# A change to a kernel

A Trainium2 kernel in raw Bass. Each change is traced through the code before it is run; then its result is given, and at the end why.

## The inputs

The reference program's inputs, by name, type and shape:

~~~text
x: float32 [16, 128, 256]
ctx_1024: float32 [16, 128, 256]
L0_xattn_w_q: float32 [256, 256]
L0_xattn_w_kv: float32 [256, 32]
L0_xattn_w_concat: float32 [256, 256]
L0_ffn_attn_nw: float32 [256]
L0_ffn_attn_nb: float32 [256]
L0_ffn_wg: float32 [256, 8]
L0_ffn_inter_w: float32 [8, 256, 1024]
L0_ffn_inter_b: float32 [8, 1024]
L0_ffn_output_w: float32 [8, 1024, 256]
L0_ffn_output_b: float32 [8, 256]
L0_ffn_res_inter_w: float32 [256, 1024]
L0_ffn_res_inter_b: float32 [1024]
L0_ffn_res_output_w: float32 [1024, 256]
L0_ffn_res_output_b: float32 [256]
L0_ffn_res_coef: float32 [256, 2]
~~~

## The kernel

This version passes the check below. Parts that the changes do not touch are left out, as marked.

~~~python
import concourse.bass as bass
from concourse import mybir
from contextlib import ExitStack
def xattn_moe_ffn_kernel(nc, x, ctx, w_q, w_kv, w_c, nw, nb, wg, inter_w, inter_b, output_w, output_b,
                         res_inter_w, res_inter_b, res_output_w, res_output_b, res_coef, out):
    f32 = mybir.dt.float32
    bf16 = mybir.dt.bfloat16
    u32 = mybir.dt.uint32
    ALU = mybir.AluOpType
    ACT = mybir.ActivationFunctionType
    AX = mybir.AxisListType.X
    P = 128
    NBATCH, L, D = x.shape
    S = NBATCH * L
    DH = w_kv.shape[1] // 2
    NH = D // DH
    E, _, F = inter_w.shape
    KC = D // P
    FC = F // P
    T = 2
    UT = T * P
    U = S // UT
    CAP = -(-S // E)
# ... lines 24 to 31 stand in the diff
    HG = NH // 4
    C2 = FC // 2
    NAO = 3
    NPS = 8
    SETS = 4
    SCALE = float(DH) ** -0.5
    ROW = D + 2
    R_RES, R_NW, R_NB = E * FC, E * FC + FC, E * FC + FC + KC
    NVEC = R_NB + KC
# ... lines 41 to 69 stand in the diff
        for b in range(T):
            add(own + 1.9 * (4 * b + 3 + 2) + 0.4, "o", u, b)
        add(own + 19.0, "oT", u)
# ... lines 73 to 96 stand in the diff
            for q in range(4):
# ... lines 98 to 104 stand in the diff
            return stack.enter_context(nc.sbuf_tensor(name, shape, dt))
        ident = sb("ident", [P, P], f32)
        tri = sb("tri", [P, P], bf16)
        ones = sb("ones", [P, P], bf16)
        past = sb("past", [P, NBATCH], f32)
        tokid = sb("tokid", [P, NBATCH], f32)
        desc = sb("desc", [P, T, E], f32)
        zrow = sb("zrow", [P, 2 * T, ROW], f32)
        mhalf = sb("mhalf", [P, T, 2], f32)
        vrow = sb("vrow", [NVEC, P], f32)
        vecT = sb("vecT", [P, NVEC], f32)
        resb = sb("resb", [P, D], f32)
        rbias = sb("rbias", [P, D], f32)
        xs = sb("xs", [P, NBATCH, D], f32)
        stats = sb("stats", [P, NBATCH, 6], f32)
        mv1 = sb("mv1", [P, NBATCH, 2], f32)
        va1 = sb("va1", [P, NBATCH], f32)
        rs1 = sb("rs1", [P, NBATCH], f32)
# ... lines 123 to 130 left out
        ao = sb("ao", [P, NAO, KC, UT], f32)
        h = sb("h", [P, 2, FC, UT], f32)
        yrow = sb("yrow", [P, 2, T, D], f32)
        ytmp = sb("ytmp", [P, T, D], f32)
        w1r = sb("w1r", [P, KC, F], f32)
        w2r = sb("w2r", [P, FC, D], f32)
        w1e = [sb(f"w1e{i}", [P, KC, F], f32) for i in range(2)]
        w2e = [sb(f"w2e{i}", [P, FC, D], f32) for i in range(2)]
        wg_raw = sb("wg_raw", [P, KC, NG], f32)
# ... lines 140 to 142 left out
        gkey = sb("gkey", [P, T, E], f32)
        gkm = sb("gkm", [P, T], f32)
        onehot = sb("onehot", [P, T, E], bf16)
        running = sb("running", [P, NBATCH + 1, E], bf16)
# ... lines 147 to 149 left out
        gloc = sb("gloc", [P, T, E], f32)
# ... lines 151 to 153 left out
        gs1 = sb("gs1", [P, T], f32)
        gw = sb("gw", [P, T], f32)
        att = ex.enter_context(ExitStack())
        ctxs = sb("ctxs", [P, 2, T, D], f32, att)
# ... lines 158 to 175 stand in the diff
        o_rows = sb("o_rows", [P, T, D], f32, att)
        oT_s = sb("oT", [P, KC, UT], f32, att)
        att.close()
        w1e += [sb(f"w1e{i}", [P, KC, F], f32) for i in range(2, SETS)]
        w2e += [sb(f"w2e{i}", [P, FC, D], f32) for i in range(2, SETS)]
        drow = sb("drow", [P, E, T, ROW], f32)
        rowid = sb("rowid", [P, E, T], u32)
        outb = sb("outb", [P, E, D], f32)
        def weights(n):
            return (w1r, w2r) if n < U else (w1e[(n - U) % SETS], w2e[(n - U) % SETS])
        def two(a):
            return a[:, :].rearrange("p (k t) -> p k t", k=KC)
        mbank = [ex.enter_context(nc.psum_tensor(f"mbank{i}", [P, 512], f32)) for i in range(2)]
        sbank = [ex.enter_context(nc.psum_tensor(f"sbank{i}", [P, 512], f32)) for i in range(2)]
        ubank = [ex.enter_context(nc.psum_tensor(f"ubank{i}", [P, 2, UT], f32)) for i in range(2)]
        pbank = [ex.enter_context(nc.psum_tensor(f"pbank{i}", [P, NH, 32], f32)) for i in range(2)]
        sems = {}
        def sem(name):
            if name not in sems:
                sems[name] = ex.enter_context(nc.semaphore(name))
            return sems[name]
        RING = {"m": mbank, "s": sbank, "u": ubank, "p": pbank}
        FREED = {
            "vec": ("vec_ready", lambda: 1),
            "ctxT": ("ctx_copied", lambda u: u + 1), "xT": ("x_copied", lambda u: u + 1),
            "q": ("q_resid", lambda u: u + 1), "kv": ("kv_copied", lambda u: u + 1),
            "vt": ("v_ready", lambda u: u + 1), "M": ("m_split", lambda u: u + 1),
            "oT": ("oT_copied", lambda u: u + 1), "proj": ("x1_ready", lambda u: u + 1),
            "cT": ("ao_ready", lambda n: n + 1), "lg": ("gate_read", lambda u: u + 1),
            "loc": ("loc_read", lambda u: u + 1), "down": ("down_read", lambda n, t: T * n + t + 1),
            "A": ("a_read", lambda u, g: G * u + g + 1), "B": ("b_exp", lambda u, g: G * u + g + 1),
            "up": ("gelu_done", lambda n, c: 2 * (C2 * n + c + 1)),
# ... lines 208 to 214 stand in the diff
            if kind == "core":
                return [("m", "cT") + k]
            if kind == "ein":
                return [("m", "cT", U + k[0])]
            if kind == "gate":
                return [("m", "lg") + k]
            if kind == "down":
                return [("m", "down") + k[:2]] if k[2] == 0 else []
            if kind in ("A", "B"):
                return [("s", kind) + k]
            if kind == "up":
                return [("u", "up") + k]
            if kind == "PV":
                return [("p", "PV", k[0], k[1] // HG)] if k[1] % HG == 0 else []
            return []
        place, before_it, held = {}, {}, {ring: [] for ring in RING}
        for step in plan:
            for ring, *key in uses(*step):
                key, line = tuple(key), held[ring]
                place[key] = RING[ring][len(line) % 2]
                before_it[key] = line[-2] if len(line) >= 2 else None
                line.append(key)
        block = ex.enter_context(nc.Block())
        @block.sync
        def _(sp):
            def small():
                sp.dma_start(xs[:, 0:T, :], x_v[0]).then_inc(sem("x_in0"), 16)
                sp.dma_start(ctxs[:, 0, :, :], ctx_v[0]).then_inc(sem("ctx_in0"), 16)
                sp.wait_ge(sem("wkv_zero"), 1)
                for part in range(2):
# ... lines 245 to 280 stand in the diff
                    sp.wait_ge(sem("down_done"), T * (U + e - SETS + 1))
                w1, w2 = weights(U + e if e >= 0 else 0)
                src1 = res_inter_w if e < 0 else inter_w[e]
                src2 = res_output_w if e < 0 else output_w[e]
                came = sem("wr_in" if e < 0 else f"we_in{e % SETS}")
                sp.dma_start(w1[:, :, :], src1.rearrange("(k p) f -> p k f", p=P)).then_inc(came, 16)
# ... lines 287 to 314 stand in the diff
                        sp.wait_ge(sem(f"disp_in{r}"), 16 * T * U // 2)
                sp.dma_start(drow[:, e, :, :], disp[e * CAP:(e + 1) * CAP, :].rearrange("(t p) d -> p t d", p=P))\
                  .then_inc(sem(f"drow_in{e}"), 16)
                sp.dma_start(outb[:, e, :], output_b[e].partition_broadcast(P)).then_inc(sem(f"outb_in{e}"), 16)
            def down(n, t, q):
                if n < U and q == 3:
                    sp.wait_ge(sem("down_read"), T * n + t + 1)
# ... lines 322 to 328 stand in the diff
                    calls[step[0]](*step[1:])
        @block.gpsimd
        def _(pool):
            done = [0]
            def own(ins):
                done[0] += 1
                ins.then_inc(sem("pool_step"), 1)
                pool.wait_ge(sem("pool_step"), done[0])
            def small():
                own(pool.memset(ident[:, :], 0.0))
                pool.affine_select(out=ident[:, :], in_=ident[:, :], compare_op=ALU.not_equal, fill=1.0, base=0,
                                   pattern=[[-1, P]], channel_multiplier=1).then_inc(sem("ident_ready"), 1)
                own(pool.memset(mhalf[:, :, :], -0.5))
                own(pool.memset(tri[:, :], 1.0))
                pool.affine_select(out=tri[:, :], in_=tri[:, :], compare_op=ALU.is_gt, fill=0.0, base=0,
                                   pattern=[[1, P]], channel_multiplier=-1).then_inc(sem("route_const"), 1)
                pool.memset(ones[:, :], 1.0).then_inc(sem("route_const"), 1)
                pool.memset(running[:, 0, :], 0.0).then_inc(sem("route_const"), 1)
                pool.iota(past[:, :], [[P, NBATCH]], base=E * CAP, channel_multiplier=1,
                          allow_small_or_imprecise_dtypes=True).then_inc(sem("route_const"), 1)
                own(pool.iota(tokid[:, :], [[P, NBATCH]], base=0, channel_multiplier=1,
                              allow_small_or_imprecise_dtypes=True))
                pool.iota(desc[:, :, :], [[0, T], [-1, E]], base=E, channel_multiplier=0,
                          allow_small_or_imprecise_dtypes=True).then_inc(sem("route_const"), 1)
                pool.memset(zrow[:, :, 0:D], 0.0).then_inc(sem("zrow_ready"), 1)
                pool.iota(zrow[:, :, D], [[P, 2 * T]], base=S, channel_multiplier=1,
                          allow_small_or_imprecise_dtypes=True).then_inc(sem("zrow_ready"), 1)
                pool.memset(zrow[:, :, D + 1], 0.0).then_inc(sem("zrow_ready"), 1)
# ... lines 357 to 366 stand in the diff
                                             ALU.subtract, ALU.mult)
# ... lines 368 to 379 stand in the diff
                pool.tensor_tensor(yy[:, c, :], va2[:, c, :], mhalf[:, :, :], ALU.pow).then_inc(sem("ln2_pow"), 1)
            def residual(u):
                c = slice(T * u, T * u + T)
# ... lines 383 to 385 left out
                pool.tensor_copy(core[:, u % 2, :, D], tokid[:, c]).then_inc(sem("tokid_ready"), 1)
                pool.tensor_scalar(oneplus[:, c], yy[:, c, 0], 1.0, None, ALU.add)
                own(pool.tensor_tensor(mrs[:, c], yy[:, c, 0], mv2[:, c, 0], ALU.mult))
                pool.wait_ge(sem("core_ready"), u + 1)
                for i in range(T * u, T * u + T):
                    own(pool.tensor_scalar(xs[:, i, :], xs[:, i, :], oneplus[:, i:i + 1], mrs[:, i:i + 1],
                                           ALU.mult, ALU.subtract))
            def combine(u):
                pool.wait_ge(sem("slot_ready"), u + 1)
                pool.wait_ge(sem("tokid_ready"), u + 1)
                if u == 0:
                    pool.wait_ge(sem("disp_zero"), 16 * (E // 2))
                    pool.wait_ge(sem("resb_in"), 16)
                for t in range(T):
                    i = T * u + t
                    pool.indirect_dma_start(out=disp[:, :], in_=core[:, u % 2, t, :], in_offset=None,
                                            out_offset=bass.IndirectOffsetOnAxis(ap=slot[:, i:i + 1], axis=0))\
                        .then_inc(sem(f"disp_in{u % 2}"), 16)
                for i in range(T * u, T * u + T):
                    own(pool.tensor_scalar(rbias[:, :], resb[:, :], coef0[:, i:i + 1], None, ALU.mult))
                    pool.tensor_tensor(xs[:, i, :], xs[:, i, :], rbias[:, :], ALU.add).then_inc(sem("xs_ready"), 1)
                    pool.wait_ge(sem("xs_ready"), i + 1)
            def down(n, t, q):
                e = n - U
                if e < 0 or q < 3:
                    return
                if e == 0 and t == 0:
                    pool.wait_ge(sem("acc_out"), 16 * (NBATCH + 1))
# ... lines 414 to 420 left out
            def end():
                for t in range(T):
                    pool.wait_ge(sem(f"y_out{t}"), 16 * E)
            calls = {"small": small, "ln1": ln1, "xn": norm_x, "kv": k_parts, "ln2": ln2, "core": residual,
                     "gw": combine, "down": down, "end": end}
            for step in plan:
                if step[0] in calls:
                    calls[step[0]](*step[1:])
        @block.tensor
        def _(pe):
            def claim(*key):
# ... lines 432 to 435 left out
                return place[key]
            def transposes(dst, src, done):
                for kc in range(KC):
                    for t in range(T):
                        o = kc * UT + t * P
                        last = nc.tensor.transpose(dst[:, o:o + P], src[:, t, kc * P:(kc + 1) * P], ident[:, :])
                last.then_inc(sem(done), 1)
            def product(dst, w, v):
                for kc in range(len(w)):
                    last = nc.tensor.matmul(dst, w[kc], v[kc], start=(kc == 0), stop=(kc == len(w) - 1))
# ... lines 446 to 452 stand in the diff
                nc.tensor.transpose(b[:, 0:NVEC], vrow[0:NVEC, :], ident[0:NVEC, 0:NVEC]).then_inc(sem("vec_done"), 1)
            def tr_ctx(u):
                pe.wait_ge(sem("ident_ready"), 1)
                pe.wait_ge(sem(f"ctx_in{u % 2}"), 16 * (u // 2 + 1))
                transposes(claim("ctxT", u), ctxs[:, u % 2, :, :], "ctxT_done")
            def tr_x(u):
                pe.wait_ge(sem("xn_ready"), u + 1)
                transposes(claim("xT", u), xn, "xT_done")
            def kv(u):
                if u == 0:
                    pe.wait_ge(sem("wkv_in"), 32)
                b = claim("kv", u)
                pe.wait_ge(sem("ctx_copied"), u + 1)
# ... lines 466 to 472 stand in the diff
                    last = product(b[:, m * UT:(m + 1) * UT], chunks(wq, slice(m * P, (m + 1) * P)), chunks(xT))
                last.then_inc(sem("q_done"), 1)
            def vt(u):
                b = claim("vt", u)
                pe.wait_ge(sem("kv_copied"), u + 1)
                for t in range(T):
                    last = nc.tensor.transpose(b[:, 32 * t:32 * t + 32], kv32[32:64, t * P:(t + 1) * P],
                                               ident[32:64, 32:64])
                last.then_inc(sem("v_done"), 1)
# ... lines 482 to 488 stand in the diff
                                            kstack[0:KS, r, bs], start=True, stop=True)
                last.then_inc(sem("a_done"), 1)
# ... lines 491 to 501 stand in the diff
                    .then_inc(sem("b_done"), 1)
            def weigh(u, g):
                k, t = G * u + g, g // HG
                if g % HG == 0:
                    claim("PV", u, t)
                b = place["PV", u, t]
                if g == 0:
                    pe.wait_ge(sem("v_ready"), u + 1)
# ... lines 510 to 516 stand in the diff
                pe.wait_ge(sem("o_ready"), T * (u + 1))
                transposes(b, o_rows, "oT_done")
            def proj(u):
# ... lines 520 to 523 left out
                for t in range(T):
                    last = product(b[:, t * D:(t + 1) * D], chunks(oT_s, slice(t * P, (t + 1) * P)), chunks(wc))
                last.then_inc(sem("proj_done"), 1)
            def cT(u):
                b = claim("cT", u)
                pe.wait_ge(sem("core_ready"), u + 1)
                transposes(b, core[:, u % 2, :, 0:D], "cT_done")
# ... lines 531 to 539 left out
            def loc(u):
# ... lines 541 to 544 left out
                for t in range(T):
                    o = b[:, t * E:(t + 1) * E]
# ... lines 547 to 549 left out
            def ein(e):
                b = claim("cT", U + e)
                pe.wait_ge(sem(f"drow_in{e}"), 16)
                transposes(b, drow[:, e, :, 0:D], "cT_done")
            def up(n, c):
                w1 = weights(n)[0]
                if c == 0:
# ... lines 557 to 559 left out
                    if n >= U:
                        e = n - U
                        pe.wait_ge(sem(f"we_in{e % SETS}"), 32 * (e // SETS + 1))
                b = claim("up", n, c)
# ... lines 564 to 567 left out
            def down(n, t, q):
                w2 = weights(n)[1]
                if q == 0:
                    claim("down", n, t)
                    pe.wait_ge(sem("gelu_done"), FC * (n + 1))
                b = place["down", n, t]
                for f in (2 * q, 2 * q + 1):
                    last = nc.tensor.matmul(b[:, 0:D], h[:, n % 2, f, t * P:(t + 1) * P], w2[:, f, :],
# ... lines 576 to 582 stand in the diff
                if step[0] in calls:
                    calls[step[0]](*step[1:])
        @block.scalar
# ... lines 586 to 591 stand in the diff
                    act.wait_ge(sem("kv_done"), u)
                copy(ctxT[:, :, :], two(place["ctxT", u])).then_inc(sem("ctx_copied"), 1)
            def x_copy(u):
                act.wait_ge(sem("xT_done"), u + 1)
                if u >= 1:
                    act.wait_ge(sem("q_done"), u)
                copy(xT[:, :, :], two(place["xT", u])).then_inc(sem("x_copied"), 1)
            def kv_copy(u):
                act.wait_ge(sem("kv_done"), u + 1)
                if u >= 1:
                    act.wait_ge(sem("k_parts"), u)
                    act.wait_ge(sem("v_done"), u)
# ... lines 604 to 616 stand in the diff
                act.wait_ge(sem("b_done"), k + 1)
                if k >= NPS:
                    act.wait_ge(sem("pv_done"), k - NPS + 1)
                nc.scalar.activation(p32[:, k % NPS, :, :], place["B", u, g][:, :].rearrange("p (h t) -> p h t", h=4),
                                     ACT.Exp, scale=SCALE).then_inc(sem("b_exp"), 1)
            def oT(u):
# ... lines 623 to 625 left out
                copy(oT_s[:, :, :], two(place["oT", u])).then_inc(sem("oT_copied"), 1)
            def affine(n):
# ... lines 628 to 630 left out
                if n >= NAO:
                    act.wait_ge(sem("up_done"), C2 * (n - NAO + 1))
                    act.wait_ge(sem("lg_done"), min(n - NAO + 1, U))
                for kc in range(KC):
                    ins = nc.scalar.activation(ao[:, n % NAO, kc, :], place["cT", n][:, kc * UT:(kc + 1) * UT],
                                               ACT.Identity, bias=vecT[:, R_NB + kc:R_NB + kc + 1],
                                               scale=vecT[:, R_NW + kc:R_NW + kc + 1])
                ins.then_inc(sem("ao_ready"), 1)
# ... lines 639 to 643 left out
            def up(n, c):
# ... lines 645 to 647 left out
                    act.wait_ge(sem("down_done"), T * (n - 1))
                for j in range(2):
                    f = 2 * c + j
# ... lines 651 to 657 stand in the diff
                    calls[step[0]](*step[1:])
        @block.vector
        def _(dve):
            V = nc.vector
            done = [0]
            def own(ins):
                done[0] += 1
                ins.then_inc(sem("dve_step"), 1)
                return done[0]
            def after(n):
                dve.wait_ge(sem("dve_step"), n)
            def small():
                V.memset(wkv[:, :, DH:32], 0.0)
                V.memset(wkv[:, :, 32 + DH:64], 0.0).then_inc(sem("wkv_zero"), 1)
                own(V.memset(v32[:, :, :, DH:DH + 1], 1.0))
                own(V.memset(kstack[KS:KS + 2, :, :], 1.0))
            def vectors():
                dve.wait_ge(sem("vec_done"), 1)
                V.tensor_copy(vecT[:, :], place["vec",][:, 0:NVEC]).then_inc(sem("vec_ready"), 1)
            def norm_stats(mv, u):
                for i in range(T * u, T * u + T):
                    n = own(V.bn_stats(stats[:, i, :], xs[:, i, :]))
                after(n)
                for i in range(T * u, T * u + T):
                    n = own(V.bn_aggr(mv[:, i, :], stats[:, i, :]))
                after(n)
            def ln1(u):
                c = slice(T * u, T * u + T)
# ... lines 686 to 712 stand in the diff
                V.scalar_tensor_tensor(out=nmax[:, 1, :], in0=place["M", u][0:T * NH, 0:P], scalar=-1.0,
                                       in1=nmax[:, 0, :], op0=ALU.mult, op1=ALU.subtract).then_inc(sem("m_split"), 1)
            def o(u, b):
                bank = place["PV", u, b]
                dve.wait_ge(sem("pv_done"), G * u + HG * (b + 1))
                if u >= 1 and b == 0:
                    dve.wait_ge(sem("oT_done"), u)
                after(own(V.reciprocal(o_rec[:, b, :], bank[:, :, DH])))
                V.tensor_tensor(o_rows[:, b, :].rearrange("p (h d) -> p h d", d=DH), bank[:, :, 0:DH],
                                o_rec[:, b, :].unsqueeze(2).broadcast_to([P, NH, DH]), ALU.mult)\
                    .then_inc(sem("o_ready"), 1)
            def proj(u):
                c = slice(T * u, T * u + T)
                dve.wait_ge(sem("proj_done"), u + 1)
                V.tensor_tensor(xs[:, c, :], xs[:, c, :], place["proj", u][:, :].rearrange("p (t d) -> p t d", t=T),
                                ALU.add).then_inc(sem("x1_ready"), 1)
            def ln2(u):
# ... lines 730 to 733 left out
                V.tensor_scalar(va2[:, c, 1], mv2[:, c, 1], 1.0 + 1e-12, 1e-17, ALU.mult, ALU.add)\
                    .then_inc(sem("ln2_var"), 1)
            def normed(u):
# ... lines 737 to 739 left out
                for t in range(T):
                    i = T * u + t
                    ins = V.tensor_scalar(core[:, u % 2, t, 0:D], xs[:, i, :], mv2[:, i, 0:1], yy[:, i, 1:2],
                                          ALU.subtract, ALU.mult)
                ins.then_inc(sem("core_ready"), 1)
            def gate(u):
# ... lines 746 to 750 left out
                L3 = place["lg", u][:, 0:T * NG].rearrange("p (t g) -> p t g", t=T)
                d = gd[:, u % 2, :, :]
                own(V.reduce_max(gmax[:, :, 0], L3[:, :, 0:E], AX))
                after(own(V.reduce_max(gmax[:, :, 1], L3[:, :, E:NG], AX)))
                V.tensor_tensor(d[:, :, 0:E], L3[:, :, 0:E], gmax[:, :, 0:1].broadcast_to([P, T, E]), ALU.subtract)
                V.tensor_tensor(d[:, :, E:NG], L3[:, :, E:NG], gmax[:, :, 1:2].broadcast_to([P, T, 2]),
                                ALU.subtract).then_inc(sem("gate_read"), 1)
                dve.wait_ge(sem("gate_read"), u + 1)
                after(own(V.scalar_tensor_tensor(out=gkey[:, :, :], in0=d[:, :, 0:E], scalar=0.0, in1=desc[:, :, :],
                                                 op0=ALU.is_ge, op1=ALU.mult)))
                after(own(V.reduce_max(gkm[:, :], gkey[:, :, :], AX)))
                if u >= 1:
                    dve.wait_ge(sem("loc_done"), u)
                after(own(V.tensor_tensor(onehot[:, :, :], desc[:, :, :],
                                          gkm[:, :].unsqueeze(2).broadcast_to([P, T, E]), ALU.is_equal)))
                i = T * u
                after(own(V.tensor_tensor(running[:, i + 1, :], running[:, i, :], onehot[:, 0, :], ALU.add)))
                V.tensor_tensor(running[:, i + 2, :], running[:, i + 1, :], onehot[:, 1, :], ALU.add)\
                    .then_inc(sem("onehot_ready"), 1)
                after(own(V.tensor_scalar(gbase[:, :], gkm[:, :], -float(CAP), float(E * CAP), ALU.mult, ALU.add)))
                own(V.tensor_tensor(gbase[:, :], gbase[:, :], past[:, i:i + T], ALU.subtract))
            def place_rows(u):
# ... lines 773 to 775 left out
                b = place["loc", u][:, 0:T * E].rearrange("p (t e) -> p t e", t=T)
                V.tensor_tensor(gloc[:, :, :], b, onehot[:, :, :], ALU.mult).then_inc(sem("loc_read"), 1)
                dve.wait_ge(sem("loc_read"), u + 1)
                after(own(V.reduce_sum(gl[:, :], gloc[:, :, :], AX)))
                own(V.tensor_scalar(gkeep[:, u % 2, :], gl[:, :], float(CAP), None, ALU.is_lt))
                after(own(V.tensor_tensor(gs0[:, :], gbase[:, :], gl[:, :], ALU.add)))
                after(own(V.tensor_tensor(gs1[:, :], gs0[:, :], gkeep[:, u % 2, :], ALU.mult)))
                own(V.tensor_tensor(slot[:, i:i + T], gs1[:, :], past[:, i:i + T], ALU.add))
            def gate_weight(u):
                i = T * u
                dve.wait_ge(sem("gate_exp"), u + 1)
                own(V.reduce_sum(gsum[:, :, 0], ge[:, :, 0:E], AX))
                after(own(V.reduce_sum(gsum[:, :, 1], ge[:, :, E:NG], AX)))
                after(own(V.reciprocal(grec[:, :, :], gsum[:, :, :])))
                own(V.tensor_tensor(coef0[:, i:i + T], ge[:, :, E], grec[:, :, 1], ALU.mult))
                n = own(V.tensor_tensor(gw[:, :], ge[:, :, E + 1], grec[:, :, 1], ALU.mult))
                V.tensor_tensor(gs0[:, :], grec[:, :, 0], gkeep[:, u % 2, :], ALU.mult).then_inc(sem("ge_read"), 1)
                after(n)
                dve.wait_ge(sem("ge_read"), u + 1)
                V.tensor_tensor(core[:, u % 2, :, D + 1], gw[:, :], gs0[:, :], ALU.mult).then_inc(sem("slot_ready"), 1)
            def rowids(e):
                dve.wait_ge(sem(f"drow_in{e}"), 16)
                V.tensor_copy(rowid[:, e, :], drow[:, e, :, D]).then_inc(sem("rowid_ready"), 1)
            def down(n, t, q):
# ... lines 800 to 802 left out
                b = place["down", n, t][:, 0:D]
                if n < U:
                    i = T * n + t
                    dve.wait_ge(sem("xs_ready"), i + 1)
                    V.scalar_tensor_tensor(out=xs[:, i, :], in0=b, scalar=coef0[:, i:i + 1], in1=xs[:, i, :],
                                           op0=ALU.mult, op1=ALU.add).then_inc(sem("down_read"), 1)
                else:
                    e = n - U
                    if t == 0:
                        dve.wait_ge(sem(f"outb_in{e}"), 16)
                    V.tensor_tensor(ytmp[:, t, :], b, outb[:, e, :], ALU.add).then_inc(sem("down_read"), 1)
                    dve.wait_ge(sem("down_read"), T * n + t + 1)
                    if e >= 2:
# ... lines 816 to 822 stand in the diff
                if step[0] in calls:
                    calls[step[0]](*step[1:])
_INS = ['x', 'ctx_1024', 'L0_xattn_w_q', 'L0_xattn_w_kv', 'L0_xattn_w_concat', 'L0_ffn_attn_nw', 'L0_ffn_attn_nb',
        'L0_ffn_wg', 'L0_ffn_inter_w', 'L0_ffn_inter_b', 'L0_ffn_output_w', 'L0_ffn_output_b', 'L0_ffn_res_inter_w',
        'L0_ffn_res_inter_b', 'L0_ffn_res_output_w', 'L0_ffn_res_output_b', 'L0_ffn_res_coef']
def kernel(**inputs):
# ... lines 829 to 834 left out
    for name in _INS:
        a = _np.ascontiguousarray(inputs[name])
        arrays[f"in_{name}"] = a
        args.append(nc.dram_tensor(f"in_{name}", a.shape, _mybir.dt.from_np(a.dtype), kind="ExternalInput").ap())
    nb, l, d = inputs['x'].shape
    args.append(nc.dram_tensor("out_rows", (nb * l + 512, d), _mybir.dt.float32, kind="ExternalOutput").ap())
# ... lines 841 to 843 left out
~~~

## The check

Each version is built for the chip and then run in the instruction-level simulator with its race detector on. The run must end, and the outputs must be finite and agree with the reference within bounds. A version can fail by a data race, a semaphore race, a deadlock, NaN or inf, wrong values, a read of memory that it has not written, or a refusal by the build. The simulator fills memory that was never written with NaN and refuses most reads of bytes that still belong to an earlier tile. The race detector takes semaphore waits and drains, with what follows from them, as order. Queue order serves between TensorE's matmuls and transposes, except in the row-tile case below; on another engine it does not order a compute instruction's write after an earlier compute instruction's read, whatever the distance. It also counts as data races, when nothing orders them, two engines on one PSUM bank and 32-partition quadrant, reads included; two matmuls from different row tiles of one tiling mode into one bank and quadrant; and two Pool instructions in which different Q7 cores both read or both write the same 16 partitions, the cores being counted from each operand's start partition. A wait on an engine's compute instruction covers its earlier compute instructions. Most reads of SBUF or PSUM bytes last written under another tensor's name are refused, padding included.

## Change 1, to the kernel above

~~~diff
--- before.py
+++ after.py
@@ -24,8 +24,6 @@
     assert CAP == UT and L == P and KC == 2
     N = U + E
     REP = 6
-    QPART = (0, 0, 0, 1, 1, 2)
-    KPART = (0, 1, 2, 0, 1, 0)
     KS = REP * DH
     NG = E + 2
     G = 4 * T
@@ -41,29 +39,35 @@
     x_v = x.rearrange("(u t) p d -> u p t d", t=T)
     ctx_v = ctx.rearrange("(u t) p d -> u p t d", t=T)
     out_v = out.rearrange("(b p) d -> b p d", p=P)
-    dram_q = nc.dram_tensor("dram_q", [2, 3, D, UT], bf16).ap()
+    dram_q = nc.dram_tensor("dram_q", [2, REP, P, KC * UT], bf16).ap()
+    dram_k = nc.dram_tensor("dram_k", [2, REP, DH, UT], bf16).ap()
     disp = nc.dram_tensor("dispatched", [E * CAP + S, ROW], f32).ap()
     PERIOD = 32.0
+    OWN = [0.0, 15.0, 36.0, 64.0]
+    while len(OWN) < U + 2:
+        OWN.append(OWN[-1] + PERIOD)
     steps = []
     def add(time, *step):
         steps.append((time, len(steps), step))
     add(-200, "small")
+    add(-60, "late")
+    add(-33, "vec")
     for u in range(U):
-        own = PERIOD * u
-        front = own - 2 * PERIOD if u != 1 else -30.0 - 24.0
-        if u >= 1:
-            add(front - PERIOD - 4, "load", u)
-        add(front + 10, "ln1", u)
-        add(front + 11, "xn", u)
-        add(front + 23.0, "ctxT", u)
-        add(front + 23.4, "xT", u)
-        add(front + 23.8, "kv", u)
-        add(front + 24.8, "q", u)
-        add(front + 27.0, "vt", u)
-        add(front + 28.5, "stack", u)
+        own = OWN[u]
+        if u >= 2:
+            add(own - 76, "load", u)
+        add(own - 54, "ln1", u)
+        add(own - 53, "xn", u)
+        add(own - 41.0, "ctxT", u)
+        add(own - 40.6, "xT", u)
+        add(own - 40.2, "kv", u)
+        add(own - 38.5, "q", u)
+        add(own - 37.0, "qrest", u)
+        add(own - 36.4, "vt", u)
+        add(max(own - 35.5, OWN[u - 2] + 14.6 if u >= 2 else -100), "stack", u)
         for g, phase in enumerate((16.0, 16.1, 18.0, 18.1, 19.8, 21.0, 21.5, 22.0)):
-            add(own - PERIOD + phase, "A", u, g)
-        add(own - PERIOD + 26.1, "M", u)
+            add(own - 32.0 + phase, "A", u, g)
+        add(own - 7.1, "M", u)
         for g in range(G):
             add(own + 1.9 * g, "B", u, g)
             add(own + 1.9 * (g + 2) + 0.3, "PV", u, g)
@@ -73,24 +77,24 @@
         add(own + 20.0, "proj", u)
         add(own + 20.4, "ln2", u)
         add(own + 25.0, "core", u)
-        add(own + 27.0, "gate", u)
+        add(own + 26.5, "gate", u)
         add(own + 31.0, "loc", u)
         add(own + PERIOD + 15.0 if u + 1 < U else own + 31.1, "gw", u)
-        mlp = own + PERIOD
         for c, phase in enumerate((17.6, 19.1, 20.9, 27.1)):
-            add(mlp + phase, "up", u, c)
-        mlp += PERIOD
+            add(OWN[u + 1] + phase, "up", u, c)
         for t in range(T):
             for q in range(4):
-                add(mlp + 1.9 * (4 * t + q) + 0.6, "down", u, t, q)
-    add(-180, "wload", -1)
-    add(2 * PERIOD, "wload", 0)
-    add(3 * PERIOD, "wload", 1)
-    add(U * PERIOD + 0.1, "wload", 2)
-    add(U * PERIOD + 0.2, "wload", 3)
+                add(OWN[u + 1] + PERIOD + 1.9 * (4 * t + q) + 0.6, "down", u, t, q)
+    for b in range(E // 2):
+        add((-30.0, -29.0, -0.5, -0.4)[b], "zero", b)
+    add(0.5, "wload", -1)
+    add(OWN[3] + 16.0, "wload", 0)
+    add(OWN[4] + 16.0, "wload", 1)
+    add(OWN[U - 1] + 31.3, "wload", 2)
+    add(OWN[U - 1] + 31.4, "wload", 3)
     for e in range(E):
-        own = (U + 1) * PERIOD + 16.0 * (e + 1)
-        add((U + 1) * PERIOD + 8.3 if e == 0 else own - 8.0, "ein", e)
+        own = OWN[U + 1] + 16.0 * (e + 1)
+        add(OWN[U + 1] + 8.3 if e == 0 else own - 8.0, "ein", e)
         for c, phase in enumerate((0.0, 4.0, 8.0, 12.0)):
             add(own + phase, "up", U + e, c)
         for t in range(T):
@@ -98,7 +102,7 @@
                 add(own + 16.0 + 1.0 + 8.0 * t + 0.1 * q, "down", U + e, t, q)
         if e + SETS < E:
             add(own + 16.0 + 12.5, "wload", e + SETS)
-    add((U + E + 4) * PERIOD, "end")
+    add(1e6, "end")
     plan = [step for _, _, step in sorted(steps)]
     with ExitStack() as ex:
         def sb(name, shape, dt, stack=ex):
@@ -158,18 +162,19 @@
         xn = sb("xn", [P, T, D], f32, att)
         ctxT = sb("ctxT", [P, KC, UT], f32, att)
         xT = sb("xT", [P, KC, UT], f32, att)
+        wq_raw = sb("wq_raw", [P, KC, D], f32, att)
         wq = sb("wq", [P, KC, D], f32, att)
         wkv = sb("wkv", [P, KC, 64], f32, att)
         wc = sb("wc", [P, KC, D], f32, att)
         qres = sb("qres", [P, KC, UT], f32, att)
-        qpart = sb("qpart", [P, 3, KC, UT], bf16, att)
+        qpart = sb("qpart", [P, 2, 3, KC, UT], bf16, att)
         kv32 = sb("kv32", [64, UT], f32, att)
         kres = sb("kres", [DH, UT], f32, att)
-        kpart = sb("kpart", [DH, 3, UT], bf16, att)
-        v32 = sb("v32", [P, 2, T, DH + 1], f32, att)
+        kpart = sb("kpart", [DH, 2, REP, UT], bf16, att)
+        v32 = sb("v32", [P, 3, T, DH + 1], f32, att)
         qstack = sb("qstack", [KS + 2, 2, NH, UT], bf16, att)
         kstack = sb("kstack", [KS + 2, 2, UT], bf16, att)
-        smax = sb("smax", [P, T * NH], f32, att)
+        smax = sb("smax", [P, NH, T], f32, att)
         nmax = sb("nmax", [T * NH, 2, P], bf16, att)
         p32 = sb("p32", [P, NPS, 4, P], f32, att)
         o_rec = sb("o_rec", [P, T, NH], f32, att)
@@ -208,7 +213,7 @@
             "PV": ("o_ready", lambda u, b: T * u + b + 1),
         }
         def uses(kind, *k):
-            if kind == "small":
+            if kind == "vec":
                 return [("m", "vec")]
             if kind in ("ctxT", "xT", "q", "kv", "vt", "M", "oT", "proj", "loc"):
                 return [("m", kind) + k]
@@ -245,36 +250,34 @@
                     sp.dma_start(wkv[:, :, 32 * part:32 * part + DH],
                                  w_kv[:, part * DH:(part + 1) * DH].rearrange("(k p) n -> p k n", p=P))\
                       .then_inc(sem("wkv_in"), 16)
-                sp.dma_start(wq[:, :, :], w_q.rearrange("(k p) n -> p k n", p=P)).then_inc(sem("wq_in"), 16)
+                sp.dma_start(wq_raw[:, :, :], w_q.rearrange("(k p) n -> p k n", p=P)).then_inc(sem("wq_in"), 16)
                 sp.dma_start(xs[:, T:2 * T, :], x_v[1]).then_inc(sem("x_in1"), 16)
                 sp.dma_start(ctxs[:, 1, :, :], ctx_v[1]).then_inc(sem("ctx_in1"), 16)
+            def late():
                 sp.dma_start(vrow[0:R_RES, :], inter_b.rearrange("e (c p) -> (e c) p", p=P)).then_inc(sem("vec_in"), 16)
                 sp.dma_start(vrow[R_RES:R_NW, :], res_inter_b.rearrange("(c p) -> c p", p=P))\
                   .then_inc(sem("vec_in"), 16)
                 sp.dma_start(vrow[R_NW:R_NB, :], nw.rearrange("(c p) -> c p", p=P)).then_inc(sem("vec_in"), 16)
                 sp.dma_start(vrow[R_NB:NVEC, :], nb.rearrange("(c p) -> c p", p=P)).then_inc(sem("vec_in"), 16)
-            def late():
                 sp.dma_start(wc[:, :, :], w_c.rearrange("(k p) n -> p k n", p=P)).then_inc(sem("wc_in"), 16)
                 sp.dma_start(wg_raw[:, :, 0:E], wg.rearrange("(k p) n -> p k n", p=P)).then_inc(sem("wg_in"), 16)
                 sp.dma_start(wg_raw[:, :, E:NG], res_coef.rearrange("(k p) n -> p k n", p=P))\
                   .then_inc(sem("wg_in"), 16)
                 sp.dma_start(resb[:, :], res_output_b.partition_broadcast(P)).then_inc(sem("resb_in"), 16)
-                sp.wait_ge(sem("zrow_ready"), 3)
-                for b in range(E // 2):
-                    sp.dma_start(disp[b * 2 * CAP:(b + 1) * 2 * CAP, :].rearrange("(t p) d -> p t d", p=P),
-                                 zrow[:, :, :]).then_inc(sem("disp_zero"), 16)
-                sp.dma_start(out[S:S + 2 * CAP, :].rearrange("(t p) d -> p t d", p=P), zrow[:, :, 0:D])\
-                  .then_inc(sem("acc_out"), 16)
+            def zero(b):
+                if b == 0:
+                    sp.wait_ge(sem("zrow_ready"), 3)
+                sp.dma_start(disp[b * 2 * CAP:(b + 1) * 2 * CAP, :].rearrange("(t p) d -> p t d", p=P),
+                             zrow[:, :, :]).then_inc(sem("disp_zero"), 16)
+                if b + 1 == E // 2:
+                    sp.dma_start(out[S:S + 2 * CAP, :].rearrange("(t p) d -> p t d", p=P), zrow[:, :, 0:D])\
+                      .then_inc(sem("acc_out"), 16)
             def load(u):
-                if u == 1:
-                    return
                 sp.wait_ge(sem("ln1_var"), u - 1)
                 sp.dma_start(xs[:, T * u:T * u + T, :], x_v[u]).then_inc(sem(f"x_in{u % 2}"), 16)
                 sp.wait_ge(sem("ctxT_done"), u - 1)
                 sp.dma_start(ctxs[:, u % 2, :, :], ctx_v[u]).then_inc(sem(f"ctx_in{u % 2}"), 16)
             def wload(e):
-                if e < 0:
-                    late()
                 if e == 2:
                     sp.wait_ge(sem("x1_ready"), U)
                 if e >= SETS:
@@ -287,28 +290,28 @@
                 sp.dma_start(w2[:, :, :], src2.rearrange("(c p) d -> p c d", p=P)).then_inc(came, 16)
             def stack(u):
                 r = u % 2
-                sp.wait_ge(sem("q_parts"), u + 1)
-                if u >= 2:
-                    sp.wait_ge(sem(f"stack_in{r}"), 12 * 16 * (u // 2))
-                sp.dma_start(dram_q[r].rearrange("a (m p) t -> p a m t", p=P), qpart[:, :, :, :])\
-                  .then_inc(sem("q_spill"), 16)
                 sp.wait_ge(sem("k_parts"), u + 1)
                 if u >= 2:
+                    sp.wait_ge(sem(f"stack_in{r}"), 2 * 16 * (u // 2))
+                sp.dma_start(dram_k[r].rearrange("a d t -> d a t"), kpart[:, r, :, :]).then_inc(sem(f"k_spill{r}"), 16)
+                sp.wait_ge(sem("q_parts"), u + 1)
+                row = 0
+                for parts in (3, 2, 1):
+                    sp.dma_start(dram_q[r, row:row + parts].rearrange("a p c -> p a c"),
+                                 qpart[:, r, 0:parts, :, :].rearrange("p a m t -> p a (m t)")).then_inc(sem(f"q_spill{r}"), 16)
+                    row += parts
+                if u >= 2:
                     sp.wait_ge(sem("b_done"), G * (u - 1))
-                for i, part in enumerate(KPART):
-                    sp.dma_start(kstack[i * DH:(i + 1) * DH, r, :], kpart[:, part, :])\
-                      .then_inc(sem(f"stack_in{r}"), 16)
-                sp.wait_ge(sem("q_spill"), 16 * (u + 1))
-                for i, part in enumerate(QPART):
-                    sp.dma_start(qstack[i * DH:(i + 1) * DH, r, :, :],
-                                 dram_q[r, part].rearrange("(h d) t -> d h t", d=DH))\
-                      .then_inc(sem(f"stack_in{r}"), 16)
+                sp.wait_ge(sem(f"k_spill{r}"), 16 * (u // 2 + 1))
+                sp.dma_start(kstack[0:KS, r, :], dram_k[r].rearrange("a d t -> (a d) t")).then_inc(sem(f"stack_in{r}"), 16)
+                sp.wait_ge(sem(f"q_spill{r}"), 3 * 16 * (u // 2 + 1))
+                sp.dma_start(qstack[0:KS, r, :, :].rearrange("r h t -> r (h t)"),
+                             dram_q[r].rearrange("a (d h) c -> (a d) (h c)", d=DH)).then_inc(sem(f"stack_in{r}"), 16)
             def maxima(u):
                 sp.wait_ge(sem("m_split"), u + 1)
-                for b in range(T):
-                    for part in range(2):
-                        sp.dma_start(qstack[KS + part:KS + part + 1, u % 2, :, b * P:(b + 1) * P],
-                                     nmax[b * NH:(b + 1) * NH, part, :]).then_inc(sem(f"m_in{u % 2}"), 16)
+                for part in range(2):
+                    sp.dma_start(qstack[KS + part:KS + part + 1, u % 2, :, :].rearrange("o h (b p) -> o (h b) p", p=P),
+                                 nmax[:, part, :]).then_inc(sem(f"m_in{u % 2}"), 16)
             def expert_in(e):
                 if e == 0:
                     for r in range(2):
@@ -322,7 +325,7 @@
                     sp.dma_start(out_v[T * n + t], xs[:, T * n + t, :]).then_inc(sem("acc_out"), 16)
             def end():
                 sp.wait_ge(sem("acc_out"), 16 * (NBATCH + 1))
-            calls = {"small": small, "load": load, "wload": wload, "stack": stack, "M": maxima, "ein": expert_in,
+            calls = {"small": small, "late": late, "zero": zero, "load": load, "wload": wload, "stack": stack, "M": maxima, "ein": expert_in,
                      "down": down, "end": end}
             for step in plan:
                 if step[0] in calls:
@@ -357,10 +360,12 @@
             def ln1(u):
                 c = slice(T * u, T * u + T)
                 pool.wait_ge(sem("ln1_var"), u + 1)
-                own(pool.tensor_tensor(rs1[:, c], va1[:, c], mhalf[:, :, 0], ALU.pow))
+                pool.tensor_tensor(rs1[:, c], va1[:, c], mhalf[:, :, 0], ALU.pow).then_inc(sem("ln1_rs"), 1)
+                pool.wait_ge(sem("ln1_rs"), u + 1)
             def norm_x(u):
-                if u >= 1:
-                    pool.wait_ge(sem("xT_done"), u)
+                if u == 0:
+                    return
+                pool.wait_ge(sem("xT_done"), u)
                 for t in range(T):
                     i = T * u + t
                     ins = pool.tensor_scalar(xn[:, t, :], xs[:, i, :], mv1[:, i, 0:1], rs1[:, i:i + 1],
@@ -368,12 +373,13 @@
                 ins.then_inc(sem("xn_ready"), 1)
             def k_parts(u):
                 pool.wait_ge(sem("kv_copied"), u + 1)
-                if u >= 1:
-                    pool.wait_ge(sem(f"stack_in{(u - 1) % 2}"), 12 * 16 * ((u - 1) // 2 + 1))
-                own(pool.tensor_copy(kpart[:, 0, :], kv32[0:DH, :]))
-                own(pool.tensor_tensor(kres[:, :], kv32[0:DH, :], kpart[:, 0, :], ALU.subtract))
-                own(pool.tensor_copy(kpart[:, 1, :], kres[:, :]))
-                pool.tensor_tensor(kpart[:, 2, :], kres[:, :], kpart[:, 1, :], ALU.subtract).then_inc(sem("k_parts"), 1)
+                if u >= 2:
+                    pool.wait_ge(sem(f"k_spill{u % 2}"), 16 * (u // 2))
+                k = kpart[:, u % 2, :, :]
+                own(pool.tensor_copy(k[:, 0:3, :], kv32[0:DH, :].unsqueeze(1).broadcast_to([DH, 3, UT])))
+                own(pool.tensor_tensor(kres[:, :], kv32[0:DH, :], k[:, 0, :], ALU.subtract))
+                own(pool.tensor_copy(k[:, 3:5, :], kres[:, :].unsqueeze(1).broadcast_to([DH, 2, UT])))
+                pool.tensor_tensor(k[:, 5, :], kres[:, :], k[:, 3, :], ALU.subtract).then_inc(sem("k_parts"), 1)
             def ln2(u):
                 c = slice(T * u, T * u + T)
                 pool.wait_ge(sem("ln2_var"), u + 1)
@@ -446,7 +452,7 @@
                 return last
             def chunks(a, cols=slice(None)):
                 return [a[:, kc, cols] for kc in range(KC)]
-            def small():
+            def vectors():
                 pe.wait_ge(sem("ident_ready"), 1)
                 pe.wait_ge(sem("vec_in"), 64)
                 b = claim("vec")
@@ -466,7 +472,7 @@
                 product(b[0:64, 0:UT], chunks(wkv), chunks(ctxT)).then_inc(sem("kv_done"), 1)
             def q(u):
                 if u == 0:
-                    pe.wait_ge(sem("wq_in"), 16)
+                    pe.wait_ge(sem("wq_ready"), KC)
                 b = claim("q", u)
                 pe.wait_ge(sem("x_copied"), u + 1)
                 for m in range(KC):
@@ -482,7 +488,7 @@
             def score_max(u, g):
                 r, bs = u % 2, slice((g // HG) * P, (g // HG + 1) * P)
                 if g == 0:
-                    pe.wait_ge(sem(f"stack_in{r}"), 12 * 16 * (u // 2 + 1))
+                    pe.wait_ge(sem(f"stack_in{r}"), 2 * 16 * (u // 2 + 1))
                 b = claim("A", u, g)
                 for i in range(4):
                     last = nc.tensor.matmul(b[:, i * P:(i + 1) * P], qstack[0:KS, r, 4 * (g % HG) + i, bs],
@@ -491,11 +497,11 @@
             def max_rows(u):
                 b = claim("M", u)
                 pe.wait_ge(sem("a_read"), G * (u + 1))
-                nc.tensor.transpose(b[0:T * NH, 0:P], smax[:, :], ident[:, :]).then_inc(sem("m_done"), 1)
+                nc.tensor.transpose(b[0:T * NH, 0:P], smax[:, :, :].rearrange("p h b -> p (h b)"), ident[:, :]).then_inc(sem("m_done"), 1)
             def scores_T(u, g):
                 r, bs = u % 2, slice((g // HG) * P, (g // HG + 1) * P)
                 if g == 0:
-                    pe.wait_ge(sem(f"m_in{r}"), 4 * 16 * (u // 2 + 1))
+                    pe.wait_ge(sem(f"m_in{r}"), 2 * 16 * (u // 2 + 1))
                 b = claim("B", u, g)
                 hs = 4 * (g % HG)
                 nc.tensor.matmul(b[:, :], kstack[:, r, bs], qstack[:, r, hs:hs + 4, bs], start=True, stop=True)\
@@ -510,7 +516,7 @@
                 pe.wait_ge(sem("b_exp"), k + 1)
                 for i in range(4):
                     last = nc.tensor.matmul(b[:, 4 * (g % HG) + i, 0:DH + 1], p32[:, k % NPS, i, :],
-                                            v32[:, u % 2, t, :], start=True, stop=True)
+                                            v32[:, u % 3, t, :], start=True, stop=True)
                 last.then_inc(sem("pv_done"), 1)
             def oT(u):
                 b = claim("oT", u)
@@ -576,7 +582,7 @@
                                             start=(f == 0), stop=(f == FC - 1))
                 if q == 3:
                     last.then_inc(sem("down_done"), 1)
-            calls = {"small": small, "ctxT": tr_ctx, "xT": tr_x, "kv": kv, "q": q, "vt": vt, "A": score_max,
+            calls = {"vec": vectors, "ctxT": tr_ctx, "xT": tr_x, "kv": kv, "q": q, "vt": vt, "A": score_max,
                      "M": max_rows, "B": scores_T, "PV": weigh, "oT": oT, "proj": proj, "core": cT, "gate": lg,
                      "loc": loc, "ein": ein, "up": up, "down": down}
             for step in plan:
@@ -586,6 +592,11 @@
         def _(act):
             def copy(dst, src, scale=1.0):
                 return nc.scalar.activation(dst, src, ACT.Copy, scale=scale)
+            def small():
+                act.wait_ge(sem("wq_in"), 16)
+                for kc in range(KC):
+                    copy(wq[:, kc, :].rearrange("p (m d h) -> p m d h", m=KC, d=DH),
+                         wq_raw[:, kc, :].rearrange("p (h m d) -> p m d h", m=KC, d=DH)).then_inc(sem("wq_ready"), 1)
             def ctx_copy(u):
                 act.wait_ge(sem("ctxT_done"), u + 1)
                 if u >= 1:
@@ -604,13 +615,13 @@
                 copy(kv32[:, :], place["kv", u][0:64, 0:UT]).then_inc(sem("kv_copied"), 1)
             def q_first(u):
                 act.wait_ge(sem("q_done"), u + 1)
-                if u >= 1:
-                    act.wait_ge(sem("q_spill"), 16 * u)
-                copy(qpart[:, 0, :, :], two(place["q", u])).then_inc(sem("q_hi"), 1)
+                if u >= 2:
+                    act.wait_ge(sem(f"q_spill{u % 2}"), 3 * 16 * (u // 2))
+                copy(qpart[:, u % 2, 0, :, :], two(place["q", u])).then_inc(sem("q_hi"), 1)
             def max_rows(u):
                 act.wait_ge(sem("m_done"), u + 1)
                 if u >= 1:
-                    act.wait_ge(sem(f"m_in{(u - 1) % 2}"), 4 * 16 * ((u - 1) // 2 + 1))
+                    act.wait_ge(sem(f"m_in{(u - 1) % 2}"), 2 * 16 * ((u - 1) // 2 + 1))
                 copy(nmax[:, 0, :], place["M", u][0:T * NH, 0:P], -1.0).then_inc(sem("m_hi"), 1)
             def scores_T(u, g):
                 k = G * u + g
@@ -651,7 +662,7 @@
                     col = (R_RES if n < U else (n - U) * FC) + f
                     nc.scalar.activation(h[:, n % 2, f, :], place["up", n, c][:, j, :], ACT.Gelu_apprx_tanh,
                                          bias=vecT[:, col:col + 1]).then_inc(sem("gelu_done"), 1)
-            calls = {"ctxT": ctx_copy, "xT": x_copy, "kv": kv_copy, "q": q_first, "M": max_rows, "B": scores_T,
+            calls = {"small": small, "ctxT": ctx_copy, "xT": x_copy, "kv": kv_copy, "q": q_first, "M": max_rows, "B": scores_T,
                      "oT": oT, "core": affine, "ein": lambda e: affine(U + e), "gw": gate_exp, "up": up}
             for step in plan:
                 if step[0] in calls:
@@ -686,27 +697,35 @@
                 dve.wait_ge(sem(f"x_in{u % 2}"), 16 * (u // 2 + 1))
                 norm_stats(mv1, u)
                 V.tensor_scalar(va1[:, c], mv1[:, c, 1], 1e-5, None, ALU.add).then_inc(sem("ln1_var"), 1)
-                if u == 0:
-                    vectors()
+            def norm_x(u):
+                if u >= 1:
+                    return
+                dve.wait_ge(sem("ln1_rs"), u + 1)
+                for t in range(T):
+                    ins = V.tensor_scalar(xn[:, t, :], xs[:, t, :], mv1[:, t, 0:1], rs1[:, t:t + 1],
+                                          ALU.subtract, ALU.mult)
+                ins.then_inc(sem("xn_ready"), 1)
             def q_rest(u):
                 dve.wait_ge(sem("q_hi"), u + 1)
-                V.tensor_tensor(qres[:, :, :], two(place["q", u]), qpart[:, 0, :, :], ALU.subtract)\
+                part = qpart[:, u % 2, :, :, :]
+                V.tensor_tensor(qres[:, :, :], two(place["q", u]), part[:, 0, :, :], ALU.subtract)\
                     .then_inc(sem("q_resid"), 1)
                 dve.wait_ge(sem("q_resid"), u + 1)
-                after(own(V.tensor_copy(qpart[:, 1, :, :], qres[:, :, :])))
-                V.tensor_tensor(qpart[:, 2, :, :], qres[:, :, :], qpart[:, 1, :, :], ALU.subtract)\
+                after(own(V.tensor_copy(part[:, 1, :, :], qres[:, :, :])))
+                V.tensor_tensor(part[:, 2, :, :], qres[:, :, :], part[:, 1, :, :], ALU.subtract)\
                     .then_inc(sem("q_parts"), 1)
             def vt(u):
                 dve.wait_ge(sem("v_done"), u + 1)
-                if u >= 2:
-                    dve.wait_ge(sem("pv_done"), G * (u - 1))
-                V.tensor_copy(v32[:, u % 2, :, 0:DH], place["vt", u][:, 0:32 * T]
+                if u >= 3:
+                    dve.wait_ge(sem("pv_done"), G * (u - 2))
+                V.tensor_copy(v32[:, u % 3, :, 0:DH], place["vt", u][:, 0:32 * T]
                               .rearrange("p (t d) -> p t d", t=T)[:, :, 0:DH]).then_inc(sem("v_ready"), 1)
             def score_max(u, g):
                 if u >= 1 and g == 0:
                     dve.wait_ge(sem("m_done"), u)
                 dve.wait_ge(sem("a_done"), G * u + g + 1)
-                V.reduce_max(smax[:, 4 * g:4 * g + 4], place["A", u, g][:, :].rearrange("p (h t) -> p h t", h=4), AX)\
+                hs = 4 * (g % HG)
+                V.reduce_max(smax[:, hs:hs + 4, g // HG], place["A", u, g][:, :].rearrange("p (h t) -> p h t", h=4), AX)\
                     .then_inc(sem("a_read"), 1)
             def max_rows(u):
                 dve.wait_ge(sem("m_hi"), u + 1)
@@ -816,7 +835,7 @@
                         dve.wait_ge(sem(f"y_out{t}"), 16 * (e - 1))
                     V.tensor_scalar(yrow[:, e % 2, t, :], ytmp[:, t, :], drow[:, e, t, D + 1:ROW], None, ALU.mult)\
                         .then_inc(sem("y_ready"), 1)
-            calls = {"small": small, "ln1": ln1, "q": q_rest, "vt": vt, "A": score_max, "M": max_rows, "o": o,
+            calls = {"small": small, "vec": vectors, "ln1": ln1, "xn": norm_x, "qrest": q_rest, "vt": vt, "A": score_max, "M": max_rows, "o": o,
                      "proj": proj, "ln2": ln2, "core": normed, "gate": gate, "loc": place_rows, "gw": gate_weight,
                      "ein": rowids, "down": down}
             for step in plan:
~~~

### Trace

1. Hunks in order.
 - QPART/KPART go; `dram_q` becomes [2, REP, P, KC*UT], `dram_k` is new.
 - `OWN` replaces uniform periods; load, q, vt, stack, M, gate, up, down, wload, ein and end are re-timed; "late", "vec", "qrest" and "zero" become steps.
 - SBUF: `wq_raw` is new; `qpart` and `kpart` get two slots, `v32` three; `smax` is [P, NH, T].
 - `uses`: "vec" takes the m bank that "small" took.
 - SP: late, zero, load, stack (`k_spill{r}`, `q_spill{r}`, two `stack_in`), maxima (two DMAs).
 - Pool: `ln1_rs`, norm_x skips u = 0, k_parts replicates.
 - PE: vectors, `wq_ready`, thresholds, `smax` view, `v32` slot.
 - ACT: `small` permutes `wq`; q_first, max_rows.
 - DVE: norm_x for u = 0, q_rest, vt, score_max, new calls.

2. Does the `wq` permutation keep head order? The code's sizes fit DH = 16, D = 256, NH = 16. `"p (h m d) -> p m d h"` puts head 2h+m, element d at column m*128 + d*8 + h. After the product, partition d*8+h of chunk m holds it, and `dram_q[r, a, d*8+h, m*256+t]` keeps it. The read `"a (d h) c -> (a d) (h c)"` gives row a*16+d and column (h, m, t), so head 2h+m lands naturally in `qstack`. `w_c` needs no matching permutation.

3. Do the six products survive? `for parts in (3, 2, 1)` writes q parts 0,1,2,0,1,0. `k[:, 0:3]` is k part 0, `k[:, 3:5]` part 1, `k[:, 5]` part 2. The pairs are 00, 10, 20, 01, 11, 02: the set the removed tuples gave, each once.

4. Spill semaphores. For u = 0, r = 0: k_spill0 reaches 16, q_spill0 reaches 48, stack_in0 reaches 32. For u = 2, SP waits `2 * 16 * (u // 2)` = 32 before rewriting either DRAM slot, and ACT waits `q_spill0` 48, Pool `k_spill0` 16. Each wait asks for the full sum of all DMAs issued on its semaphore so far. PE's 32*(u//2+1) matches. Rewriting `qstack` waits `b_done` G*(u-1), covering PE's reads for u-2.

5. Maxima. `smax[:, hs:hs + 4, g // HG]` transposes to row h*2+b; the destination `"o h (b p) -> o (h b) p"` has stride 128 and 32 rows, in the same order. `m_in` is now 2*16 per unit at both PE and ACT. These agree.

6. `qres` reuse: the write for u = 1 (step -22) follows a read for u = 0 (step -37). ln1(1) is at -39 and ln1(2) at -18, so no `after` falls between. The m ring runs vt(0) -36.4, vec -33, ctxT(1) -26: ctxT(1)'s `before_it` is vt(0), freed by `v_ready`, a DVE instruction later than that read. PE's q(1), ACT's `q_hi` and DVE follow. That orders it, given that `claim` (body left out) waits on `before_it`.

7. `v32` with three slots: vt(3) waits `pv_done` G*(3-2) = 8, meaning every PV of u = 0. `xn` at u = 0 is written by DVE after `ln1_rs`; Pool at u = 1 waits `xT_done` 1. `wq` is written by two ACT copies, and PE waits `wq_ready` KC = 2. Closed by those counts.

8. The bank rings depend on the plan. `place[key] = RING[ring][len(line) % 2]` rotates two m banks, so each use needs the one two places earlier freed. All engines walk one sorted plan, so the PE work that the freeing of a bank waits for must precede the claiming step. The shortest new gap is q to qrest: for u = 3, q is at 25.5, lg(0) at 26.5, qrest at 27.0, vt at 27.6. vt is the second m use after q and comes after qrest. This one holds.

9. The longest hold is down: the m claim comes at q = 0 (`if k[2] == 0`), and the bank is freed by `down_read` T*n+t+1. PE raises `down_done` only at q = 3, with `stop=(f == FC - 1)` there. So the hold spans 5.7 time units, in which at most one other m use may stand. In the uniform frame the holds are at 0.6..6.3 and 8.2..13.9, with the m cluster from about 19 on.

10. With the new times, is that still so? `OWN` = 0, 15, 36, 64, 96, ... For u = 0 down sits at OWN[1] + 32 = 47: t = 0 at 47.6, 49.5, 51.4, 53.3; t = 1 at 55.2, 57.1, 59.0, 60.9. For u = 2 (own 36): oT at 55.0, proj at 56.0. For u = 3 (own 64): M at 56.9. For u = 4 (own 96): ctxT 55.0, xT 55.4, kv 55.8, q 57.5.

11. Unit count: CAP = ceil(S/E) = UT gives U = E; the zero tuple has four entries for E // 2, fitting E = 8. The m line reads loc(1), down(0,0), oT(2), ctxT(4), down(0,1), xT(4), kv(4), proj(2), M(3). The tie at 55.0 is irrelevant. kv(4) has `before_it` = ("down", 0, 1), freed at `down_read` ≥ 2. Were U only 4, M(3) would take that place after proj(2).

12. Can `down_read` reach 2 then? PE is at kv(4), step 55.8. The matmuls of down(0,1) for q = 1, 2, 3 stand at 57.1, 59.0, 60.9, later in PE's own stream, so `down_done` for t = 1 has not been raised. DVE's opening lines of `down` are left out, but the result it reads is complete only at q = 3, and SP waits on the same count at q = 3. PE therefore waits for a read of a result that it must itself produce later: a cycle in program order on every schedule.

13. Other irregular unit: u = 1 has down at OWN[2] + 32 = 68, holds 68.6..74.3 and 76.2..81.9; oT(3) is at 83, so it is clear. From u = 2 on, OWN[3] + 32 = 96 = OWN[4] restores the uniform frame. Only down(0,1) collides.

14. Remaining places: `zero` issues all E // 2 fills before Pool's combine wait 16*(E // 2); `load` starts at u = 2 because `small` loads 0 and 1. The SBUF total cannot be formed from what is printed; growth is around 10 KiB per partition.

15. Weighing: data mapping, counts and slot reuse close. The m-bank cycle at down(0,1) against kv(4) is independent of timing and rests on `claim` waiting for `FREED`, which the ring tables exist for. The forecast is a hang with PE stuck in that claim.

Verdict before the run: it deadlocks (chance of passing: 6 in 100).

### Result

The version deadlocked.

~~~text
DeadlockException: Deadlock detected!
simulate(): machine quiescent with 16 timeline(s) still parked — deadlock:
  Core 0: PE waits for DVE, DVE waits for PE.
  Core 0: PE is stuck at I-1344 (EventSemaphore, just before kernel.py:451): down_read (Sem129) is 1 and must be >
~~~

## Trying a fix

Step 12, on the line of uses in steps 10 and 11, found this: PE's claim for kv(4) needs `down_read` 2, and Sem129 stands at 1, the count of down(0,0). PE's own matmuls q = 1 to 3 of down(0,1) stand behind that claim.

~~~diff
--- before.py
+++ after.py
@@ -85,5 +85,5 @@
         for t in range(T):
             for q in range(4):
-                add(OWN[u + 1] + PERIOD + 1.9 * (4 * t + q) + 0.6, "down", u, t, q)
+                add(OWN[u + 1] + PERIOD + (1.9 if u else 1.0) * (4 * t + q) + 0.6, "down", u, t, q)
     for b in range(E // 2):
         add((-30.0, -29.0, -0.5, -0.4)[b], "zero", b)
~~~

Unit 0's down steps now run from 47.6 to 54.6, after gw(0) at 47.0 and loc(1) at 46.0, and before oT(2) and ctxT(4) at 55.0. Neither hold contains another m use. Units 1 and later keep their spacing, and at most one other m use stands in any of their holds. No memory or count changes. The remaining risk is a race or a wrong value in the later units, which the deadlock kept the run from reaching. Chance of passing: 85 in 100.

The patched version passed the check.

The run confirms that ending unit 0's down steps at 54.6, before the m uses at 55.0, removes the deadlock, and that no later fault was hidden behind it; the patched version was not run on a chip. The patch cures the fault. It gives up only the 1.9 spacing of unit 0's down steps in the plan. That PE stopped in kv(4)'s claim rests on the partly left-out `claim`.

## Why change 1 failed

The rule comes from the code: with two banks that alternate, the PE work that the freeing of a bank waits for must stand in PE's stream before the claim that needs that bank. Before the change the uniform holds, 0.6..6.3 and 8.2..13.9, lay clear of the m steps clustered from about 19. A chip would hang too (not run): the Trainium skill's page on debugging hangs lists unsatisfiable semaphore waits as a cause.

The trace in hindsight. Step 12 decided it, on the times of step 10 and the m line of step 11. Step 13 holds: unit 1's holds, 68.6..74.3 and 76.2..81.9, meet no other m step.

Steps 6 and 15 rested on `claim`, whose body is partly left out, and step 12 on DVE's unprinted opening of `down`. The PE stop on `down_read` bears out that claim waits for the freeing count; the message does not name the wait DVE is in. The patched version leaves the data mapping and spill counts of steps 2 to 5 unchanged, so they pass the check in the simulator.

To carry over. When a change re-times steps in a sorted plan that also assigns rotating PSUM banks, list the ring's uses inside every accumulation split over several steps, above all for irregular first units. With two banks, a second other claim before the closing matmul makes PE wait for itself.
